# A change to a kernel

A Trainium2 kernel in raw Bass. Each change is traced through the code before it is run; then its result is given, and at the end why.

## The inputs

From the reference program:

~~~python
kernel_name = 'mk_perceiver_d2_seqx_r8_e2c65c'
~~~

The reference program's inputs, by name, type and shape:

~~~text
x: float32 [4, 128, 128]
ctx_1024: float32 [4, 2048, 128]
L0_xattn_Wq: float32 [128, 128]
L0_xattn_bq: float32 [128]
L0_xattn_Wk: float32 [128, 128]
L0_xattn_bk: float32 [128]
L0_xattn_Wv: float32 [128, 128]
L0_xattn_bv: float32 [128]
L0_xattn_Wo: float32 [128, 128]
L0_xattn_bo: float32 [128]
L0_attn_W_in: float32 [128, 512]
L0_attn_conv_w: float32 [256, 1, 4]
L0_attn_conv_b: float32 [256]
L0_attn_W_x: float32 [256, 40]
L0_attn_W_dt: float32 [8, 256]
L0_attn_b_dt: float32 [256]
L0_attn_A_log: float32 [256, 16]
L0_attn_D: float32 [256]
L0_attn_W_out: float32 [256, 128]
L0_ffn_w_gate: float32 [512, 128]
L0_ffn_w_up: float32 [512, 128]
L0_ffn_w_down: float32 [128, 512]
L1_xattn_Wg: float32 [128, 128]
L1_xattn_bg: float32 [128]
L1_xattn_Wo: float32 [128, 128]
L1_xattn_bo: float32 [128]
L1_attn_w_qkv: float32 [384, 128]
L1_attn_w_proj: float32 [128, 128]
L1_attn_b_proj: float32 [128]
L1_attn_rel_bias_table: float32 [32, 16]
L1_ffn_W1: float32 [512, 128]
L1_ffn_b1: float32 [512]
L1_ffn_W2: float32 [128, 512]
L1_ffn_b2: float32 [128]
~~~

## The kernel

This version passes the check below. Parts that the changes do not touch are left out, as marked.

~~~python
from contextlib import ExitStack
import concourse.bass as bass
from concourse import mybir
ALU = mybir.AluOpType
ACT = mybir.ActivationFunctionType
F32 = mybir.dt.float32
BF16 = mybir.dt.bfloat16
AX = mybir.AxisListType.X
P = 128
NB = 4
D = 128
T = NB * P
NH, HD = 16, 8
HG = 4
NG = NH // HG
# ... lines 16 to 33 left out
EARLY = [("x", T), ("ident", P), ("wqT", D), ("wkT", D), ("wvT", D)]
COLS = [("bq", 1), ("bk", 1), ("bv", 1), ("head_mask", HG), ("conv_b", DH), ("b_dt", DH), ("d_skip", DH),
        ("a_log", DH * NS), ("b1", IC), ("bg", 1), ("one_hot", BC), ("woT", D), ("head_rows", D)]
LATE = [("w_in", 4 * P), ("w_x", DH * DBC), ("w_dt", DH * P), ("w_out", DH * D), ("w_gateT", INNER),
        ("w_upT", INNER), ("w_downT", INNER), ("w1T", INNER), ("w2T", INNER), ("wgT", D), ("wo1", D),
        ("wqkvT", 3 * D), ("w_projT", D), ("bias_table", NH), ("bias_hot", 2 * P)]
ROWS = ["bo0", "bo1", "b_proj", "b2"]
LAG = 2
INVERSE, INVERSE_T, VALUES, SCALE, PROJECT, ADD, RSTD, NORM, TURN = 6, 7, 8, 9, 10, 11, 11, 12, 13
def due(t, stage):
    b = (t - stage) // NG
    return b if (t - stage) % NG == 0 and 0 <= b < NB else None
# ... lines 46 to 52 stand in the diff
              (3, 4, [(3, 0), (5, 0)], (4, 0))]
def places(fields):
    at, out = 0, {}
    for name, width in fields:
        out[name] = (at, at + width)
        at += width
    return out, at
def two_layers(nc, early, cols, late, rows, ctx_T, taps, ctx, out):
    st = ExitStack()
    with st:
# ... lines 63 to 72 left out
        rows_sb = sb("rows_sb", [P, len(ROWS), D])
        def E(name):
            return early_sb[:, ea[name][0]:ea[name][1]]
        def C(name, i=0, n=1):
            return cols_sb[:, co[name][0] + i:co[name][0] + i + n]
        def L(name):
            return late_sb[:, la[name][0]:la[name][1]]
        def row(name):
            return rows_sb[:, ROWS.index(name), :]
        ident = E("ident")
        ctx_T_sb = sb("ctx_T_sb", [P, NB, NC, P])
        ctx_sb = sb("ctx_sb", [P, NB, NC, D])
# ... lines 85 to 88 left out
        X += [sb(f"x{i}", [P, NB, D])[:, :, :] for i in range(1, 7)]
        xb = sb("xb", [P, NB, D])
# ... lines 91 to 94 left out
        xn = sb("xn", [P, NB, D])
        xn_T = sb("xn_T", [P, T])
# ... lines 97 to 102 left out
        k_groups = sb("k_groups", [P, NG, T])
# ... lines 104 to 113 left out
        def turn(branch, shape, dt=F32, at=None):
# ... lines 115 to 118 left out
            at = used.get(branch, 0) if at is None else at
            used[branch] = at + words
            assert used[branch] <= REGION, (branch, used[branch])
            flat = region[:, at:at + words]
# ... lines 123 to 129 left out
        wz = turn("heads", [2, HG, NG, HG, HD], at=used["ssm"])
# ... lines 131 to 143 left out
        state = turn("ssm", [3, T], at=loop_at)
        c_sb = turn("ssm", [2, T])
        read = turn("ssm", [3, T])
        skip = turn("skip", [DH, P], at=loop_at + 12 * T)
# ... lines 148 to 155 left out
        q_heads = turn("heads", [HG, T], at=8960)
# ... lines 157 to 167 left out
        q_rnd = turn("swiglu", [NB, D])
        xq = sb("xq", [P, NB, D], BF16)
# ... lines 170 to 189 left out
        p2 = turn("gated", [2, 4, 512])
# ... lines 191 to 206 left out
        bank = [st.enter_context(nc.psum_tensor(f"bank{i}", [P, 512], F32)) for i in range(8)]
        def spread_bank(n):
            return 1 if n == 1 else 0
        def drives_before(k):
            return k - DH * sum(n < k // DH for n in BY_PE)
        def spreads_before(n):
            return n - sum(m < n for m in BY_PE)
        def late_proj(b):
            return bank[b - 2][:, 0:P]
# ... lines 216 to 223 stand in the diff
            return bank[4 if v == 0 and i == 1 else 6]
        def v_tok_at(v):
            return bank[6 if v else 4][:, 2 * P:3 * P]
        names = """taps_in early_in cols_in late_in rows_in bias_out bias_in stored consts ones_set eps_set act_step dve_step
            pool_step w_red w_diag w_all w_scaled w_quant bias_vec bias_sb ln_mv ln_rstd xn xnT xnT_sb x_ready
            xb_ready q_ps q_heads wz kv_ps k_first k_sb vT_sb v_tok_ps v_ps v_sb scores neg_max probs probs_T_ps
            probs_T_sb pv inv_sum invT_ps invT_sb spread_ps o_sb attn proj gates_ps conv_ps w_tap u gate_sb dbc_ps
            bc_hi bc_parts dt_sb dt_ps sp_abs sp_exp dt_base delta delta_rest du du_rest read_last skip a_neg pads k_pads b_ps c_ps c_sb
            decay drive drive_pe b_tok_ps b_tok duT duT_sb du_B state read y y2 out_ps q_mul q_rnd h_mul h_rnd xq q_gate xqT xqT_sb gate_ps up_ps silu
            hid hq hqT hqT_sb down g_ps g_sb g_scores c_gate_ps c_gate row_max shift p2 p2T p2T_sb mix mix_sb
            fin ext ext_ps ext_row rng z_inv z_out xnT_all xq8 hid_ps hid_sb h_round h_clip h_q h_q_last down8""".split()
        S = {n: sem("s_" + n) for n in names}
# ... lines 236 to 238 left out
        def done(ins, name):
            return ins.then_inc(S[name], 1)
        block = st.enter_context(nc.Block())
        @block.sync
        def _(sp_):
# ... lines 244 to 246 left out
            sp_.dma_start(cols_sb[:, :], cols).then_inc(S["cols_in"], 16)
            for b in range(1, NB):
                sp_.dma_start(ctx_T_sb[:, b, :, :], ctx_T[b]).then_inc(ctx_T_in[b], 16)
            sp_.dma_start(rows_sb[:, :, :].rearrange("p r d -> p (r d)"),
                          rows.partition_broadcast(P)).then_inc(S["rows_in"], 16)
# ... lines 252 to 260 left out
            sp_.wait_ge(S["x_ready"], 3 * NB)
            by_query = bass.AP(bias_dram, P - 1, [[REL + 1, P], [P * (REL + 2), NH], [1, P]])
            sp_.dma_start(rel_bias[:, :, :], by_query).then_inc(S["bias_in"], 16)
            for b in (0, 2):
                sp_.wait_ge(S["x_ready"], 5 * NB + b + 1)
# ... lines 266 to 268 left out
        def _(pool):
# ... lines 270 to 284 left out
            def add_bias(i, name):
                pool.wait_ge(S["rows_in"], 16)
                if i:
                    pool.wait_ge(S["x_ready"], NB * i)
                else:
                    pool.wait_ge(S["early_in"], 16)
                done(pool.tensor_tensor(xb[:, :, :], X[i], row(name)[:, None, :].to_broadcast([P, NB, D]), ALU.add),
# ... lines 292 to 295 left out
            for j in range(CONV):
                done(pool.tensor_tensor(w_tap[:, j, :], L("w_in")[:, 0:DH * P], w_tap[:, j, :], ALU.mult), "w_tap")
            pool.wait_ge(S["w_scaled"], 1)
            def quantise_weight(i):
# ... lines 300 to 302 left out
                link(pool.tensor_scalar(w_tmp[:, :], L(w_names[i]), w_inv[:, i:i + 1], ROUND, ALU.mult, ALU.add))
# ... lines 304 to 326 left out
        def _(act):
# ... lines 328 to 332 left out
            def rsqrt_var(i, b):
                act.wait_ge(S["ln_mv"], NB * i + b + 1)
                link(act.activation(lnv[:, b:b + 1], mv[:, b, 1:2], ACT.Ln, bias=eps_col[:, :]))
                done(act.activation(rstd[:, b:b + 1], lnv[:, b:b + 1], ACT.Exp, scale=-0.5), "ln_rstd")
            def copy_xn_T(n, b):
                act.wait_ge(S["xnT"], NB * n + b + 1)
                dst = xn_pad[:, b, CONV - 1:] if n == 1 else xn_T[:, b * P:b * P + P]
                if n == 1:
                    act.wait_ge(S["pads"], 2)
                done(act.activation(dst, turned_xn(n, b), ACT.Copy), "xnT_sb")
            def keys(v):
                act.wait_ge(S["kv_ps"], 2 * v + 2 if v else 1)
                act.wait_ge(S["k_pads"], 1)
                for g in range(NG):
                    rows = slice(32 * g, 32 * g + 32)
                    ins = act.activation(k_groups[rows, g, v * P:v * P + P], bank[6][rows, 0:P], ACT.Identity,
                                         bias=C("bk")[rows, :])
# ... lines 350 to 352 left out
            def values(v):
                act.wait_ge(S["kv_ps"], 2 * v + 2)
                done(act.activation(v_T[:, :], kv_bank(v, 1)[:, P:2 * P], ACT.Identity, bias=C("bv")), "vT_sb")
            def channel_inputs(i):
                b0, b1, conv_at, _ = SSM_GROUPS[i]
                n = (b1 - b0) * P
                for hf in range(DH):
                    shared = conv_at[0][0] == conv_at[1][0]
                    act.wait_ge(S["conv_ps"], DH * i + (DH if shared else hf + 1))
                    at, col = conv_at[hf]
                    done(act.activation(u[:, hf, b0 * P:b1 * P], bank[at][:, col:col + n], ACT.Silu,
                                        bias=C("conv_b", hf)), "u")
            def gates(i):
                b0, b1, _, (gate_bank, at) = SSM_GROUPS[i]
                n = (b1 - b0) * P
                act.wait_ge(S["gates_ps"], i + 1)
                done(act.activation(gate[:, :, b0 * P:b1 * P],
                                    bank[gate_bank][:, at:at + DH * n].rearrange("p (h t) -> p h t", h=DH),
                                    ACT.Silu), "gate_sb")
            def heads_out(v):
                act.wait_ge(S["pv"], v + 1)
                if v >= 1:
# ... lines 375 to 384 stand in the diff
                    if ph == 0 and t % NG == 3 and t // NG + 1 < NB:
                        keys(t // NG + 1)
                    if t < 4 * NB:
                        w = ph * 16 + t
                        v, g = w // NG, t % NG
                        act.wait_ge(S["neg_max"], w + 1)
                        if w >= 4:
                            act.wait_ge(S["probs_T_ps"], w - 3)
# ... lines 393 to 402 left out
                        values(0)
                    if ph == 0 and t % NG == 3 and t // NG + 1 < NB:
                        values(t // NG + 1)
                    if due(t, VALUES) is not None:
                        heads_out(ph * NB + due(t, VALUES))
                    if due(t, RSTD) is not None:
                        rsqrt_var(1 if ph == 0 else 5, due(t, RSTD))
                        if ph == 0 and due(t, RSTD) == NB - 1:
# ... lines 411 to 420 stand in the diff
            rsqrt_var(0, 0)
            rsqrt_var(0, 1)
            copy_xn_T(0, 0)
            rsqrt_var(0, 2)
            copy_xn_T(0, 1)
            rsqrt_var(0, 3)
            act.wait_ge(S["cols_in"], 16)
            keys(0)
            copy_xn_T(0, 2)
            copy_xn_T(0, 3)
            done(act.activation(one_hot_b[:, :], C("one_hot", 0, BC), ACT.Copy), "consts")
            done(act.activation(ident_b[:, :], ident, ACT.Copy), "consts")
            done(act.activation(ident_255[:, :], ident[0:2 * IC, 0:2 * IC], ACT.Copy, scale=INV255), "consts")
            a_rates = a_neg[:, :, :].rearrange("p a n -> p (a n)")
            link(act.activation(a_rates, C("a_log", 0, DH * NS), ACT.Exp))
            done(act.activation(a_rates, a_rates, ACT.Copy, scale=-1.0), "a_neg")
# ... lines 437 to 443 left out
            for hf in range(DH):
                done(act.activation(skip[:, hf, :], ident, ACT.Copy, scale=C("d_skip", hf)), "skip")
            act.wait_ge(S["dbc_ps"], 1)
            done(act.activation(dt_low[96:96 + DTR, :], bank[6][96:96 + DTR, :], ACT.Copy), "dt_sb")
            done(act.activation(bc_parts[:, :], bank[6][0:3 * BC, :], ACT.Copy), "bc_hi")
            act.preload_act_table_set("natural_log_exp_and_others")
            for hf in range(DH):
                act.wait_ge(S["dt_ps"], hf + 1)
                done(act.activation(sp[:, hf, 0, :], bank[4 + hf][:, :], ACT.Abs, bias=C("b_dt", hf)), "sp_abs")
# ... lines 453 to 456 left out
            def copy_c(n):
# ... lines 458 to 460 left out
                done(act.activation(c_sb[:, n % 2, :], bank[2][:, :], ACT.Copy), "c_sb")
            def copy_du_T(hf):
                act.wait_ge(S["duT"], hf + 1)
                done(act.activation(du_T[:, :, hf, :], bank[1][:, :].rearrange("p (b c) -> p b c", b=NB), ACT.Copy),
                     "duT_sb")
            def scale_du(n):
                i = BY_PE.index(n)
# ... lines 468 to 472 left out
                for b in range(NB):
                    ins = act.activation(du_B[:, b].rearrange("p h c -> p (h c)"), du_T[:, b].rearrange("p h c -> p (h c)"),
                                         ACT.Copy, scale=b_tok[:, b, n:n + 1])
                done(ins, "du_B")
            act.wait_ge(S["a_neg"], 1)
            for k in range(NS * DH):
# ... lines 479 to 488 left out
                if k == 0:
                    copy_c(0)
                    act.wait_ge(S["b_tok_ps"], 1)
                    done(act.activation(b_tok[:, :, :].rearrange("p b n -> p (b n)"), bank[5][:, 0:NB * NS], ACT.Copy),
# ... lines 493 to 497 left out
            for b in range(NB):
                rsqrt_var(2, b)
# ... lines 500 to 504 left out
            def copy_xq_T(b):
                act.wait_ge(S["xqT"], b + 1)
                done(act.activation(xq_T[:, b * P:b * P + P], turned_xq(b), ACT.Copy), "xqT_sb")
# ... lines 508 to 515 left out
            def copy_hq_T(b):
                act.wait_ge(S["hqT"], b + 1)
                done(act.activation(hq_T[:, b].rearrange("p c t -> p (c t)"),
                                    bank[5 + b % 2][:, 0:256].bitcast(BF16), ACT.Copy), "hqT_sb")
# ... lines 520 to 536 left out
            def copy_g(b):
                act.wait_ge(S["g_ps"], b + 1)
                done(act.activation(g_T[:, b * P:b * P + P], bank[4 + b % 2][:, b * P:b * P + P], ACT.Copy),
                     "g_sb")
            rsqrt_var(3, 0)
            rsqrt_var(3, 1)
            copy_xn_T(2, 0)
            rsqrt_var(3, 2)
            copy_g(0)
            rsqrt_var(3, 3)
            copy_xn_T(2, 1)
            copy_xn_T(2, 2)
            copy_xn_T(2, 3)
# ... lines 550 to 552 left out
            def copy_mix(b):
                act.wait_ge(S["mix"], 4 * (b + 1))
                if b >= 2:
                    act.wait_ge(S["fin"], b - 1)
                done(act.activation(mix_T[:, b % 2, :], bank[6][:, (b % 2) * P:(b % 2) * P + P], ACT.Copy), "mix_sb")
            for b in range(NB):
                act.wait_ge(S["shift"], b + 1)
                for g in range(4):
                    if g == 1 and b >= 1:
                        copy_mix(b - 1)
                    if b >= 2:
# ... lines 564 to 575 stand in the diff
            heads_out(2 * NB - 1)
            rsqrt_var(5, 2)
            rsqrt_var(5, 3)
            act.preload_act_table_set("gelu_and_others")
            for b in (2, 3):
                act.wait_ge(S["xn"], 5 * NB + b + 1)
                done(act.activation(X[5][:, b, :], late_proj(b), ACT.Copy), "x_ready")
            act.wait_ge(S["z_out"], 1)
            for c in range(IC):
                act.wait_ge(S["hid_ps"], c + 1)
                done(act.activation(h_T[:, c, :], bank[c][:, :], ACT.Gelu, scale=zs[:, 0, 5:6],
                                    bias=C("b1", c)), "hid_sb")
# ... lines 588 to 593 left out
            for b in (1, 3):
                act.wait_ge(S["x_ready"], 5 * NB + b + 1)
                act.dma_start(out[b], X[6][:, b, :]).then_inc(S["stored"], 16)
        @block.vector
        def _(dve):
# ... lines 599 to 609 left out
            def moments(i, b):
                if i:
                    dve.wait_ge(S["x_ready"], NB * (i - 1) + b + 1)
                link(dve.bn_stats(stats[:, b, :], X[i][:, b, :]))
                done(dve.bn_aggr(mv[:, b, :], stats[:, b, :]), "ln_mv")
            def normed(i, b):
                dve.wait_ge(S["ln_rstd"], NB * i + b + 1)
                done(dve.tensor_scalar(xn[:, b, :], X[i][:, b, :], mv[:, b, 0:1], rstd[:, b:b + 1],
                                       ALU.subtract, ALU.mult), "xn")
# ... lines 619 to 626 left out
            def reduce_weight(i):
                dve.wait_ge(S["late_in"], 16)
                done(dve.tensor_reduce(w_red[:, i:i + 1], L(w_names[i]), AX, ALU.add if i < 3 else ALU.max,
                                       apply_absolute_value=True), "w_red")
            def weight_sums():
                dve.wait_ge(S["bias_vec"], 1)
                done(dve.tensor_copy(bias_vec[:, :], bank[6][0:NH, 2 * P:4 * P]), "bias_sb")
                link(dve.tensor_reduce(w_pair[:, :], bank[6][0:2, P:2 * P], AX, ALU.max))
                link(dve.tensor_scalar(w_scale[:, 0:3], bank[6][:, 0:3], 1.0 / (INNER * D), 1e-5, ALU.mult, ALU.max))
                done(dve.tensor_scalar(w_diag[:, :], ident[0:2, 0:2], w_pair[:, 0:1], None, ALU.mult), "w_diag")
            def weight_inverses():
                dve.wait_ge(S["w_all"], 1)
# ... lines 639 to 645 stand in the diff
                    if ph == 0:
# ... lines 647 to 653 stand in the diff
                dve.wait_ge(S["probs_T_ps"], w + 1)
                if w // NG >= 2:
                    dve.wait_ge(S["pv"], w // NG - 1)
                done(dve.tensor_copy(probs_T[:, w % (2 * NG)].rearrange("p h k -> p (h k)"),
                                     bank[3 + w % 2][:, :]), "probs_T_sb")
            def scaled(v):
                dve.wait_ge(S["o_sb"], v + 1)
                dve.wait_ge(S["spread_ps"], v + 1)
# ... lines 662 to 678 left out
            def attention(ph):
                i_out = 1 if ph == 0 else 5
                for t in range(STEPS[ph]):
                    if t < 4 * NB:
# ... lines 683 to 690 left out
                            if w >= 4:
                                dve.wait_ge(S["probs"], w - 3)
                            done(dve.tensor_reduce(neg_max[:, w % 4, :], src, AX, ALU.max, negate=True), "neg_max")
                        else:
                            dve.wait_ge(S["bias_in"], 16)
                            dve.wait_ge(S["probs"], w - 2)
                            for j in range(HG):
                                ins = dve.tensor_tensor_reduce(neg_biased[:, t % 3, j, :], src[:, j, :],
# ... lines 699 to 705 stand in the diff
                        dve.wait_ge(S["v_ps"], 1)
# ... lines 707 to 712 stand in the diff
                        scaled(ph * NB + due(t, SCALE))
                    if due(t, ADD) is not None:
                        b = due(t, ADD)
                        v = ph * NB + b
                        dve.wait_ge(S["proj"], v + 1)
                        dve.wait_ge(S["xb_ready"], 1 if ph == 0 else 3)
                        done(dve.tensor_tensor(X[i_out][:, b, :], bank[5][:, 2 * P:3 * P], xb[:, b, :], ALU.add),
                             "x_ready")
                        moments(i_out, b)
                    if due(t, NORM) is not None:
                        normed(i_out, due(t, NORM))
# ... lines 724 to 748 left out
            def affine_bounds(i, w):
                z = zs[:, i, :]
                at = mark(dve.tensor_scalar(z[:, 7:8], rng[:, i, 1:2], z[:, 1:2], 255.0, ALU.mult, ALU.mult))
                done(dve.tensor_tensor(z[:, 5:6], z[:, 0:1], w_scale[:, w:w + 1], ALU.mult), "z_out")
                after(at)
# ... lines 754 to 760 left out
            done(dve.memset(k_groups[:, :, :].rearrange("p g k -> p (g k)"), 0.0), "k_pads")
            dve.wait_ge(S["early_in"], 16)
            moments(0, 0)
            moments(0, 1)
            normed(0, 0)
            moments(0, 2)
            normed(0, 1)
            moments(0, 3)
            queries(0, 0)
            normed(0, 2)
            normed(0, 3)
# ... lines 772 to 777 left out
            for hf in range(DH):
                dve.wait_ge(S["sp_abs"], hf + 1)
                ins = dve.tensor_scalar(du[:, hf, :], bank[4 + hf][:, :], C("b_dt", hf), 0.0, ALU.add, ALU.max)
# ... lines 781 to 797 left out
            for k in range(NS * DH):
# ... lines 799 to 804 left out
                if k // DH in BY_PE:
                    dve.wait_ge(S["drive_pe"], DH * BY_PE.index(k // DH) + k % DH + 1)
# ... lines 807 to 823 left out
            for b in range(NB):
                dve.wait_ge(S["out_ps"], b + 1)
                done(dve.tensor_tensor(X[2][:, b, :], bank[b][:, 0:P], X[1][:, b, :], ALU.add), "x_ready")
                moments(2, b)
            def token_steps(src, size, step, inv, mul, pair, ready, between=()):
                cols = slice(2 * pair, 2 * pair + 2)
                between = list(between) + [None] * 3
                at = mark(dve.tensor_reduce(size[:, cols], src[:, cols, :], AX, ALU.max, apply_absolute_value=True))
                if between[0]:
                    between[0]()
                after(at)
                at = mark(dve.tensor_scalar(step[:, cols], size[:, cols], 1e-5, None, ALU.max))
                if between[1]:
                    between[1]()
                after(at)
                at = mark(dve.reciprocal(inv[:, cols], step[:, cols]))
                if between[2]:
                    between[2]()
                after(at)
                done(dve.tensor_scalar(mul[:, cols], inv[:, cols], 127.0, None, ALU.mult), ready)
            normed(2, 0)
            normed(2, 1)
            dve.wait_ge(S["xn"], 2 * NB + 2)
            token_steps(xn, q_abs, q_step, q_inv, q_mul, 0, "q_mul",
                        [lambda: normed(2, 2), lambda: normed(2, 3)])
# ... lines 849 to 874 left out
            for b in range(NB):
                dve.wait_ge(S["down"], b + 1)
                done(dve.scalar_tensor_tensor(X[3][:, b, :], bank[7 if b % 2 else 0][:, 0:D], h_out[:, b:b + 1],
                                              X[2][:, b, :], ALU.mult, ALU.add), "x_ready")
                moments(3, b)
                if b:
                    normed(3, b - 1)
            normed(3, NB - 1)
# ... lines 883 to 890 left out
            def finish_gated(b):
                dve.wait_ge(S["p2"], 4 * b + 4)
                link(dve.tensor_reduce(sums[:, b:b + 1], part_sum[:, b, :], AX, ALU.add))
                link(dve.reciprocal(inv[:, b:b + 1], sums[:, b:b + 1]))
                dve.wait_ge(S["fin"], b + 1)
                dve.wait_ge(S["xb_ready"], 2)
                done(dve.scalar_tensor_tensor(X[4][:, b, :], bank[7][:, 128 + (b % 2) * P:256 + (b % 2) * P],
                                              inv[:, b:b + 1], xb[:, b, :], ALU.mult, ALU.add), "x_ready")
# ... lines 899 to 902 left out
            dve.wait_ge(S["c_gate"], 1)
            shifts(0)
            for b in range(NB):
                for g in range(4):
                    w = 4 * b + g
                    dve.wait_ge(S["p2T"], w + 1)
                    if w >= 4:
                        dve.wait_ge(S["mix"], w - 3)
# ... lines 911 to 927 stand in the diff
                link(dve.bn_stats(stats[:, b, :], late_proj(b)))
                done(dve.bn_aggr(mv[:, b, :], stats[:, b, :]), "ln_mv")
            def late_normed(b):
                dve.wait_ge(S["ln_rstd"], 5 * NB + b + 1)
                done(dve.tensor_scalar(xn[:, b, :], late_proj(b), mv[:, b, 0:1], rstd[:, b:b + 1],
                                       ALU.subtract, ALU.mult), "xn")
            turned_probs(8 * NB - 2)
            inverse(2 * NB - 1)
            normed(5, 1)
# ... lines 937 to 984 left out
            for b in range(NB):
                dve.wait_ge(S["down8"], b + 1)
                done(dve.scalar_tensor_tensor(X[6][:, b, :], bank[3 + b][:, 0:D], zs[:, 1, 5:6], xb[:, b, :],
                                              ALU.mult, ALU.add), "x_ready")
        @block.tensor
        def _(pe):
            def mm(dst, lhsT, rhs, start=True, stop=True):
                return pe.matmul(dst, lhsT, rhs, start=start, stop=stop)
# ... lines 993 to 999 stand in the diff
                    else:
                        pe.wait_ge(S["w_scaled"], 1)
                        pe.wait_ge(S["xnT_sb"], NB * n + b)
                elif b >= 2:
                    pe.wait_ge(S["xnT_sb"], NB * n + b - 1)
                if n == 0 and b == 0:
                    pe.wait_ge(S["wz"], HG)
                done(pe.transpose(turned_xn(n, b), xn[:, b, :], ident), "xnT")
            def keep_warm(n, at):
                for _ in range(n):
                    mm(bank[at][:, 0:2 * P], ones[:, :].bitcast(BF16)[:, 0:P], ones[:, :].bitcast(BF16))
            def keys_values(v, i):
# ... lines 1012 to 1015 left out
                for j in range(HG):
                    pe.wait_ge(ctx_T_rest_in if v == 0 and j >= HG // 2 else ctx_T_in[v], 16)
                    for g in range(NG):
                        ins = mm(kv_bank(v, i)[32 * g:32 * g + 32, i * P:i * P + P],
                                 wz[:, i, j, g].rearrange("p k d -> p (k d)"),
                                 ctx_T_sb[:, v, NG * j + g, :], j == 0, j == HG - 1)
                done(ins, "kv_ps")
# ... lines 1023 to 1026 left out
            def weight_sums():
# ... lines 1028 to 1031 left out
                mm(bank[6][:, 0:3], ones[:, :], w_red[:, 0:3])
                pe.transpose(bank[6][0:2, P:2 * P], w_red[:, 3:5], ident)
                done(mm(bank[6][0:NH, 2 * P:4 * P], L("bias_table")[0:NBUCKET, :], L("bias_hot")[0:NBUCKET, :]), "bias_vec")
            def spread_maxima():
                pe.wait_ge(S["w_diag"], 1)
                done(mm(bank[6][:, 8:10], ones[0:2, :], w_diag[:, :]), "w_all")
            def channels(i, part):
                b0, b1, conv_at, (gate_bank, at) = SSM_GROUPS[i]
                n = (b1 - b0) * P
                pe.wait_ge(S["xnT_sb"], NB + b1)
                if part == "gates":
                    for hf in range(DH):
                        ins = mm(bank[gate_bank][:, at + hf * n:at + hf * n + n],
                                 L("w_in")[:, (DH + hf) * P:(DH + hf + 1) * P], xn_pad[:, b0:b1, CONV - 1:])
# ... lines 1046 to 1049 left out
                for j in range(CONV):
                    ins = mm(bank[conv_bank][:, col:col + n], w_tap[:, j, part * P:part * P + P],
                             xn_pad[:, b0:b1, j:j + P], j == 0, j == CONV - 1)
                done(ins, "conv_ps")
            def self_queries_keys(b0, b1):
                cols = slice(b0 * P, b1 * P)
                pe.wait_ge(S["xnT_sb"], 3 * NB + b1)
                if b0:
                    pe.wait_ge(S["q_heads"], NB + b0)
# ... lines 1059 to 1064 stand in the diff
                    ins = mm(bank[7][:, b * P:b * P + P], xn_T[:, b * P:b * P + P], L("wqkvT")[:, 2 * D:3 * D])
                done(ins, "v_ps")
            def turn_probs(w):
                pe.wait_ge(S["probs"], w + 1)
                if w >= 2:
                    pe.wait_ge(S["probs_T_sb"], w - 1)
                if w == 1:
                    pe.wait_ge(S["v_sb"], 1)
                for j in range(HG):
                    ins = pe.transpose(bank[3 + w % 2][:, j * P:j * P + P], probs[:, w % 4, j, :], ident)
                done(ins, "probs_T_ps")
            def turn_inverse(ph, b):
# ... lines 1077 to 1084 left out
                if ph == 0 and b >= 2:
                    pe.wait_ge(S["xnT_sb"], NB + 1)
                done(pe.transpose(sums_bank(v)[0:NH, 0:P], inv_sum[:, v % 2, :], ident), "invT_ps")
            def heads(ph, b):
# ... lines 1089 to 1091 left out
                pe.wait_ge(S["q_heads"], (ph + 1) * NB)
                if v == 2 * NB - 1:
                    pe.wait_ge(S["o_sb"], v)
                elif b >= 1:
                    pe.wait_ge(S["x_ready"], (0 if ph == 0 else 4 * NB) + b)
                for j in range(HG):
                    for g in range(NG):
                        ins = mm(bank[5][32 * g:32 * g + 32, 0:P],
# ... lines 1100 to 1102 left out
            def spread_inverse(ph, b):
                v = ph * NB + b
                pe.wait_ge(S["invT_sb"], v + 1)
                done(mm(sums_bank(v)[:, P:2 * P], C("head_rows", 0, D)[0:NH, :], inv_T[:, :]), "spread_ps")
            def attention(ph):
                w_o = C("woT", 0, D) if ph == 0 else L("w_projT")
                for t in range(STEPS[ph]):
                    if t < 4 * NB:
                        b, g = t // NG, t % NG
                        if ph == 0 and t < NG - 1:
                            pe.wait_ge(S["k_first"], t + 1)
# ... lines 1114 to 1125 stand in the diff
                        pe.wait_ge(S["wz"], 2 * HG)
                        keys_values(0, 1)
                    if ph == 0 and t == 1:
                        pe.wait_ge(S["xnT_sb"], NB)
                        done(mm(bank[5][:, P:T], E("wqT"), xn_T[:, P:T]), "q_ps")
                    if ph == 0 and t % NG in (1, 2) and t // NG + 1 < NB:
                        keys_values(t // NG + 1, t % NG - 1)
                    if 0 <= t - LAG < 4 * NB:
# ... lines 1134 to 1138 left out
                    if due(t, INVERSE_T) is not None:
                        turn_inverse(ph, due(t, INVERSE_T))
                    if due(t, VALUES) is not None:
                        heads(ph, due(t, VALUES))
                        spread_inverse(ph, due(t, VALUES))
                    if ph == 0 and due(t, TURN) is not None:
                        turn_xn(1, 1, due(t, TURN))
                    if ph == 0:
# ... lines 1147 to 1155 stand in the diff
                        v = ph * NB + due(t, PROJECT)
                        pe.wait_ge(S["attn"], v + 1)
                        done(mm(bank[5][:, 2 * P:3 * P], attn_T[:, v % 2, :], w_o), "proj")
                    if ph == 0 and t == WEIGHTS + 5:
                        weight_sums()
                    if ph == 0 and t == WEIGHTS + 6:
                        spread_maxima()
            pe.wait_ge(S["ones_set"], 1)
# ... lines 1164 to 1166 left out
            turn_xn(0, 0, 0)
            turn_xn(0, 0, 1)
            pe.wait_ge(S["xnT_sb"], 1)
            done(mm(bank[5][:, 0:P], E("wqT"), xn_T[:, 0:P]), "q_ps")
# ... lines 1171 to 1174 left out
            for i, (b0, b1, _, _) in enumerate(SSM_GROUPS):
                cols = slice(b0 * P, b1 * P)
                for hf in range(DH):
                    pe.wait_ge(S["u"], DH * i + hf + 1)
                    ins = mm(bank[6][0:DBC, cols], L("w_x")[:, hf * DBC:(hf + 1) * DBC], u[:, hf, cols],
# ... lines 1180 to 1182 left out
            for hf in range(DH):
                done(mm(bank[4 + hf][:, :], L("w_dt")[96:96 + DTR, hf * P:hf * P + P], dt_low[96:96 + DTR, :]), "dt_ps")
# ... lines 1185 to 1187 left out
            def spread_b(n):
# ... lines 1189 to 1194 left out
                if n not in BY_PE:
                    done(mm(bank[spread_bank(n)][:, :], one_hot_b[0:3 * BC, n:n + 1].to_broadcast([3 * BC, P]),
                            bc_parts[:, :]), "b_ps")
            def spread_c(n):
                if n >= 1:
                    pe.wait_ge(S["c_sb"], n)
                done(mm(bank[2][:, :], one_hot_b[0:3 * BC, NS + n:NS + n + 1].to_broadcast([3 * BC, P]),
                        bc_parts[:, :]), "c_ps")
            def tokens_of_b():
                pe.wait_ge(S["dt_base"], 1)
                for b in range(NB):
                    for hf in range(DH):
                        ins = mm(bank[5][:, b * NS:b * NS + NS], u[:, hf, b * P:b * P + P],
                                 L("w_x")[:, hf * DBC:hf * DBC + NS], hf == 0, hf == DH - 1)
# ... lines 1209 to 1217 left out
            def drive(k):
                n, hf = k // DH, k % DH
                pe.wait_ge(S["du_B"], BY_PE.index(n) + 1)
# ... lines 1221 to 1230 left out
            for hf in range(DH):
                mm(bank[6 + hf][:, :], skip[:, hf, :], u[:, hf, :], True, False)
            for k in range(NS * DH):
# ... lines 1234 to 1248 left out
                done(mm(bank[6 + hf][:, :], ident, read[:, k % 3, :], False, n == NS - 1), "y")
            for hf in range(DH):
                pe.wait_ge(S["y2"], hf + 1)
                for b in range(NB):
                    ins = mm(bank[b][:, 0:P], y2[:, hf, b * P:b * P + P],
                             L("w_out")[:, hf * D:hf * D + D], hf == 0, hf == DH - 1)
# ... lines 1255 to 1261 left out
            def gate_up(b):
# ... lines 1263 to 1266 left out
                done(mm(bank[1 + b % 2][:, :], xq_T[:, b * P:b * P + P], wq[0][:, :]), "gate_ps")
                if b >= 2:
                    pe.wait_ge(S["hid"], b - 1)
                done(mm(bank[3 + b % 2][:, :], xq_T[:, b * P:b * P + P], wq[1][:, :]), "up_ps")
# ... lines 1271 to 1278 left out
            def down(b):
                pe.wait_ge(S["w_quant"], 3)
                pe.wait_ge(S["hqT_sb"], b + 1)
                if b >= 2:
                    pe.wait_ge(S["x_ready"], 2 * NB + b - 1)
                for c in range(IC):
                    ins = mm(bank[7 if b % 2 else 0][:, 0:D], hq_T[:, b, c, :], wq[2][:, c * P:c * P + P],
# ... lines 1286 to 1306 left out
            def gated_queries(b):
                pe.wait_ge(S["xnT_sb"], 2 * NB + b + 1)
                if b >= 2:
                    pe.wait_ge(S["g_sb"], b - 1)
                done(mm(bank[4 + b % 2][:, b * P:b * P + P], L("wgT"), xn_T[:, b * P:b * P + P]), "g_ps")
            def gated_scores(b, g):
                if b >= 1:
                    pe.wait_ge(S["p2"], 4 * (b - 1) + g + 1)
                done(mm(bank[g][:, :], g_T[:, b * P:b * P + P],
                        ctx_T_sb[:, b, 4 * g:4 * g + 4, :].rearrange("p c k -> p (c k)")), "g_scores")
            def mix(b, g):
                w = 4 * b + g
                pe.wait_ge(ctx_in[b], 16)
                pe.wait_ge(S["p2T_sb"], w + 1)
                if g == 0 and b >= 1:
                    pe.wait_ge(S["mix_sb"], b)
                for c in range(4):
                    ins = mm(bank[6][:, (b % 2) * P:(b % 2) * P + P], ctx_sb[:, b, HG * c + g, :], p2_T[:, w % 4, c, :],
                             g == 0 and c == 0, g == 3 and c == 3)
                done(ins, "mix")
            def project_mix(b):
                pe.wait_ge(S["mix_sb"], b + 1)
                if b >= 1:
                    pe.wait_ge(S["x_ready"], 3 * NB + b)
                else:
                    pe.wait_ge(S["c_gate"], 1)
                done(mm(bank[7][:, 128 + (b % 2) * P:256 + (b % 2) * P], mix_T[:, b % 2, :], L("wo1")), "fin")
            turn_xn(3, 2, 0)
            gated_queries(0)
            pe.wait_ge(S["g_sb"], 1)
            pe.wait_ge(S["x_ready"], 2 * NB + 3)
            for g in range(4):
                gated_scores(0, g)
                if g == 1:
                    for b in range(1, NB):
                        turn_xn(3, 2, b)
            pe.wait_ge(S["xnT_sb"], 3 * NB)
            for b in range(NB):
                ins = mm(bank[7][:, b:b + 1], xn_T[:, b * P:b * P + P], C("bg"))
# ... lines 1346 to 1349 left out
            for b in range(NB):
                for g in range(4):
                    w = 4 * b + g
                    pe.wait_ge(S["p2"], w + 1)
                    if w >= 2:
                        pe.wait_ge(S["p2T_sb"], w - 1)
                    for c in range(4):
                        ins = pe.transpose(bank[4 + w % 2][:, c * P:c * P + P], p2[:, b % 2, g, c * P:c * P + P], ident)
                    done(ins, "p2T")
                    if b + 1 < NB:
                        gated_scores(b + 1, g)
                    if g >= 2:
# ... lines 1362 to 1373 stand in the diff
                pe.wait_ge(S["xb_ready"], 3)
                pe.wait_ge(S["neg_max"], 8 * NB)
                mm(late_proj(b), ident, xb[:, b, :], True, False)
                pe.wait_ge(S["attn"], v + 1)
                done(mm(late_proj(b), attn_T[:, v % 2, :], L("w_projT"), False, True), "proj")
            def turn_last_xn(b):
                pe.wait_ge(S["xn"], 5 * NB + b + 1)
                ins = pe.transpose(bank[6][:, b * P:b * P + P], xn[:, b, :], ident)
                if b == NB - 1:
                    done(ins, "xnT_all")
            def extremes(i):
# ... lines 1385 to 1388 left out
                done(mm(bank[7][:, 256:256 + 2 * IC], ext_row[:, i:i + 1].to_broadcast([2 * IC, P]), ident_255[:, :]),
# ... lines 1390 to 1404 left out
            pe.wait_ge(S["x_ready"], 5 * NB)
            pe.wait_ge(S["w_quant"], 5)
            for c in range(IC):
                done(mm(bank[c][:, :], wq[3][:, c * P:c * P + P], xq_T[:, :]), "hid_ps")
            extremes(1)
            for i, c in enumerate((0, 1, IC - 1, 2)):
# ... lines 1411 to 1414 left out
                for b in range(NB):
                    ins = mm(bank[3 + b][:, 0:D], h_q[:, c, b * P:b * P + P], wq[4][:, c * P:c * P + P],
# ... lines 1417 to 1431 left out
def packed(inputs):
    import numpy as np
    a = {k: np.asarray(v) for k, v in inputs.items()}
    def rows_of(m, at=0):
        out = np.zeros((P, m.shape[1]), np.float32)
        out[at:at + m.shape[0]] = m
# ... lines 1438 to 1442 left out
    head_mask = np.zeros((P, HG), np.float32)
    one_hot = np.zeros((P, BC), np.float32)
    for p in range(P):
        head_mask[p, p // HD % HG] = HD ** -0.5
        if p < 3 * BC:
            one_hot[p, p % BC] = 1.0
    head_rows = np.zeros((P, D), np.float32)
# ... lines 1450 to 1455 left out
    cols = {"bq": col(a["L0_xattn_bq"]), "bk": col(a["L0_xattn_bk"]), "bv": col(a["L0_xattn_bv"]), "head_mask": head_mask,
# ... lines 1457 to 1460 left out
    late = {"w_in": a["L0_attn_W_in"], "w_x": by_chunk(w_x), "w_dt": rows_of(a["L0_attn_W_dt"], 96),
            "w_out": by_chunk(a["L0_attn_W_out"]), "w_gateT": a["L0_ffn_w_gate"].T, "w_upT": a["L0_ffn_w_up"].T,
            "w_downT": by_chunk(a["L0_ffn_w_down"].T), "w1T": a["L1_ffn_W1"].T, "w2T": by_chunk(a["L1_ffn_W2"].T),
            "wgT": a["L1_xattn_Wg"].T, "wo1": a["L1_xattn_Wo"], "wqkvT": a["L1_attn_w_qkv"].T,
            "w_projT": a["L1_attn_w_proj"].T, "bias_table": rows_of(a["L1_attn_rel_bias_table"]), "bias_hot": buckets()}
    rows = [a[n] for n in ("L0_xattn_bo", "L1_xattn_bo", "L1_attn_b_proj", "L1_ffn_b2")]
    context = a["ctx_1024"]
    return {
        "early": np.ascontiguousarray(np.concatenate([early[n] for n, _ in EARLY], 1)),
        "cols": np.ascontiguousarray(np.concatenate([cols[n] for n, _ in COLS], 1)),
        "late": np.ascontiguousarray(np.concatenate([late[n] for n, _ in LATE], 1)),
        "rows": np.ascontiguousarray(np.concatenate(rows)),
        "ctx_T": np.ascontiguousarray(context.reshape(NB, P, NG, HG, D).transpose(0, 4, 3, 2, 1).reshape(NB, D, NC, P)),
# ... lines 1474 to 1476 left out
def kernel(**inputs):
# ... lines 1478 to 1482 left out
    out = nc.dram_tensor("out", (NB, P, D), F32, kind="ExternalOutput").ap()
# ... lines 1484 to 1486 left out
~~~

## The check

Each version is built for the chip and then run in the instruction-level simulator with its race detector on. The run must end, and the outputs must be finite and agree with the reference within bounds. A version can fail by a data race, a semaphore race, a deadlock, NaN or inf, wrong values, a read of memory that it has not written, or a refusal by the build. The simulator fills memory that was never written with NaN and refuses most reads of bytes that still belong to an earlier tile.

## Change 1, to the kernel above

~~~diff
--- before.py
+++ after.py
@@ -46,7 +46,7 @@
 STEPS = NG * (NB - 1) + TURN + 1, 4 * NB
 BY_PE = tuple(range(5, NS, 2))
 WEIGHTS = 9
-LAST_TURN, LAST_QK = 2, 6
+LAST_TURN, LAST_QK = 3, 5
 CHANNELS = {17: [(0, 0)], 18: [(0, 1)], 23: [(0, "gates"), (1, "gates")], 25: [(1, 0), (1, 1)]}
 FILLS = {"early_in": 20, "bc_parts": 16, "hidden": 12, "hidden_rest": 12, "swiglu_out": 4}
 SSM_GROUPS = [(0, 2, [(0, 0), (0, 2 * P)], (1, 0)), (2, 3, [(2, 0), (2, P)], (2, 2 * P)),
@@ -216,8 +216,12 @@
         def sums_bank(v):
             return bank[2 if v == 2 * NB - 1 else 7]
         def turned_xn(n, b):
-            at = bank[[7 - b % 2 * 4, 6 if b else 7, 5 + b % 2, 7 if b == 3 else b][n]]
+            at = bank[[7 - b % 2 * 4, 6 if b else 7, 5 + b % 2, 7 if b >= 2 else 0][n]]
             return at[:, 3 * P:4 * P] if n == 1 else at[:, b * P:b * P + P]
+        def self_query_at(b):
+            return bank[5][:, b * P:b * P + P] if b else bank[1][:, 0:P]
+        def self_key_at(b):
+            return bank[6][:, b * P:b * P + P] if b else bank[2][:, 0:P]
         def turned_xq(b):
             return bank[0 if b % 2 else 7][:, 0:P // 2].bitcast(BF16)
         def kv_bank(v, i):
@@ -375,10 +379,10 @@
                     act.wait_ge(S["attn"], v)
                 done(act.activation(o_T[:, :], bank[5][:, 0:P], ACT.Copy), "o_sb")
             def self_keys(b):
-                act.wait_ge(S["kv_ps"], 2 * NB + 1 + b // (NB - 1))
+                act.wait_ge(S["kv_ps"], 2 * NB + 1 + min(b, 2))
                 for g in range(NG):
                     rows = slice(32 * g, 32 * g + 32)
-                    ins = act.activation(k_groups[rows, g, b * P:b * P + P], bank[6][rows, b * P:b * P + P], ACT.Copy)
+                    ins = act.activation(k_groups[rows, g, b * P:b * P + P], self_key_at(b)[rows, :], ACT.Copy)
                 done(ins, "k_sb")
             def attention(ph):
                 for t in range(STEPS[ph]):
@@ -411,10 +415,16 @@
                             act.preload_act_table_set("silu_and_others")
                     if ph == 0 and due(t, TURN) is not None:
                         copy_xn_T(1, due(t, TURN))
-                    if ph == 1 and t in (1, 4, LAST_QK + 1):
-                        self_keys((1, 4, LAST_QK + 1).index(t) + 1)
+                    if ph == 1 and t == 0:
+                        copy_mix(NB - 1)
+                        rsqrt_var(4, NB - 2)
+                    if ph == 1 and t == 1:
+                        rsqrt_var(4, NB - 1)
+                    if ph == 1 and t in (2, LAST_QK + 1, LAST_QK + 2):
+                        self_keys((2, LAST_QK + 1, LAST_QK + 2).index(t) + 1)
                     if ph == 1 and t == LAST_TURN:
-                        copy_xn_T(3, NB - 1)
+                        copy_xn_T(3, 2)
+                        copy_xn_T(3, 3)
             act.preload_act_table_set("natural_log_exp_and_others")
             act.wait_ge(S["early_in"], 16)
             act.wait_ge(S["eps_set"], 1)
@@ -564,12 +574,13 @@
                         act.wait_ge(S["p2T"], 4 * (b - 2) + g + 1)
                     done(act.activation(p2[:, b % 2, g, :], bank[g][:, :], ACT.Exp, bias=shift[:, b:b + 1],
                                         accum_out=part_sum[:, b, g:g + 1]), "p2")
-                if b >= 1:
+                    if b == NB - 1 and g == 1:
+                        act.wait_ge(S["xnT"], 3 * NB + 2)
+                        copy_xn_T(3, 0)
+                    if b == NB - 1 and g == 2:
+                        copy_xn_T(3, 1)
+                if 1 <= b < NB - 1:
                     rsqrt_var(4, b - 1)
-            copy_mix(NB - 1)
-            for b in range(NB - 1):
-                copy_xn_T(3, b)
-            rsqrt_var(4, NB - 1)
             self_keys(0)
             attention(1)
             heads_out(2 * NB - 2)
@@ -639,7 +650,7 @@
                 link(dve.tensor_scalar(w_scale[:, 3:5], bank[6][:, 8:10], INV127, 1e-8, ALU.mult, ALU.max))
                 done(dve.reciprocal(w_inv[:, :], w_scale[:, :]), "w_scaled")
             def queries(ph, b):
-                dve.wait_ge(S["q_ps"], (2 if b else 1) if ph == 0 else 3 + b // (NB - 1))
+                dve.wait_ge(S["q_ps"], (2 if b else 1) if ph == 0 else 3 + min(b, 2))
                 dve.wait_ge(S["cols_in"], 16)
                 cols = slice(b * P, b * P + P)
                 for j in range(HG):
@@ -647,7 +658,7 @@
                         ins = dve.tensor_scalar(q_heads[:, j, cols], bank[5][:, cols], C("bq"), C("head_mask", j),
                                                 ALU.add, ALU.mult)
                     else:
-                        ins = dve.tensor_scalar(q_heads[:, j, cols], bank[5][:, cols], C("head_mask", j), None,
+                        ins = dve.tensor_scalar(q_heads[:, j, cols], self_query_at(b), C("head_mask", j), None,
                                                 ALU.mult)
                 done(ins, "q_heads")
             def turned_probs(w):
@@ -699,7 +710,7 @@
                                                                rel_bias[:, HG * g + j, :], -1.0, HIGHEST,
                                                                ALU.add, ALU.min, neg_max[:, w % 4, j:j + 1])
                             done(ins, "neg_max")
-                    query_steps = (2, 3, 4) if ph == 0 else (1, 3, LAST_QK + 1)
+                    query_steps = (2, 3, 4) if ph == 0 else (2, LAST_QK + 1, LAST_QK + 2)
                     if t in query_steps:
                         queries(ph, query_steps.index(t) + 1)
                     if ph == 1 and t in (LAST_TURN + 2, LAST_TURN + 3):
@@ -707,6 +718,15 @@
                         for b in range(2):
                             b += 2 * (t - LAST_TURN - 2)
                             done(place_values(b, bank[7][:, b * P:b * P + P]), "v_sb")
+                    if ph == 1 and t == 0:
+                        finish_gated(NB - 2)
+                        moments(4, NB - 2)
+                    if ph == 1 and t == 1:
+                        normed(4, NB - 2)
+                        finish_gated(NB - 1)
+                        moments(4, NB - 1)
+                    if ph == 1 and t == 2:
+                        normed(4, NB - 1)
                     if 0 <= t - LAG < 4 * NB:
                         turned_probs(ph * 16 + t - LAG)
                     if due(t, SCALE) is not None:
@@ -911,17 +931,15 @@
                     done(dve.tensor_copy(p2_T[:, w % 4].rearrange("p c q -> p (c q)"), bank[4 + w % 2][:, :]), "p2T_sb")
                     if b + 1 < NB:
                         maximum(b + 1, g)
-                    if g == 2 and b >= 1:
+                    if g == 2 and 1 <= b < NB - 1:
                         finish_gated(b - 1)
                         moments(4, b - 1)
+                    if b == NB - 1 and g == 1:
+                        queries(1, 0)
                 if b + 1 < NB:
                     shifts(b + 1)
-                if b >= 1:
+                if 1 <= b < NB - 1:
                     normed(4, b - 1)
-            finish_gated(NB - 1)
-            moments(4, NB - 1)
-            queries(1, 0)
-            normed(4, NB - 1)
             attention(1)
             def late_moments(b):
                 dve.wait_ge(S["proj"], NB + b + 1)
@@ -993,7 +1011,10 @@
             def turn_xn(i, n, b):
                 pe.wait_ge(S["xn"], NB * i + b + 1)
                 if n == 3:
-                    pe.wait_ge(S["p2"] if b < 3 else S["x_ready"], 4 * NB)
+                    if b >= 2:
+                        pe.wait_ge(S["x_ready"], 4 * NB)
+                    else:
+                        pe.wait_ge(S["p2"], 4 * (NB - 1) + 1)
                 elif n == 1:
                     if b == 0:
                         pe.wait_ge(S["attn"], 2)
@@ -1059,6 +1080,13 @@
                     pe.wait_ge(S["k_sb"], NB + b0)
                 done(mm(bank[5][:, cols], L("wqkvT")[:, 0:D], xn_T[:, cols]), "q_ps")
                 done(mm(bank[6][:, cols], L("wqkvT")[:, D:2 * D], xn_T[:, cols]), "kv_ps")
+            def self_first_query():
+                pe.wait_ge(S["xnT_sb"], 3 * NB + 1)
+                pe.wait_ge(S["p2"], 4 * NB - 2)
+                done(mm(self_query_at(0), L("wqkvT")[:, 0:D], xn_T[:, 0:P]), "q_ps")
+            def self_first_key():
+                pe.wait_ge(S["p2"], 4 * NB - 1)
+                done(mm(self_key_at(0), L("wqkvT")[:, D:2 * D], xn_T[:, 0:P]), "kv_ps")
             def self_values():
                 pe.wait_ge(S["xnT_sb"], 4 * NB)
                 for b in range(NB):
@@ -1114,12 +1142,20 @@
                         else:
                             pe.wait_ge(S["k_sb"], ph * NB + b + 1)
                         pe.wait_ge(S["q_heads"], ph * NB + b + 1)
+                        if ph == 1 and t == 0:
+                            pe.wait_ge(S["xnT_sb"], 3 * NB + 2)
                         if t >= 3:
                             pe.wait_ge(S["probs" if ph == 0 else "neg_max"], ph * 16 + t - 2)
                         for j in range(HG):
                             ins = mm(bank[t % 3][:, j * P:j * P + P],
                                      q_heads[:, j, b * P:b * P + P], k_groups[:, g, b * P:b * P + P])
                         done(ins, "scores")
+                    if ph == 1 and t == 0:
+                        mix(NB - 1, 2)
+                        mix(NB - 1, 3)
+                    if ph == 1 and t == 1:
+                        project_mix(NB - 1)
+                        self_queries_keys(1, 2)
                     if ph == 0 and t == 0:
                         turn_xn(0, 0, 2)
                         turn_xn(0, 0, 3)
@@ -1147,9 +1183,10 @@
                         for group, part in CHANNELS.get(t, ()):
                             channels(group, part)
                     if ph == 1 and t == LAST_TURN:
-                        turn_xn(4, 3, NB - 1)
+                        turn_xn(4, 3, 2)
+                        turn_xn(4, 3, 3)
                     if ph == 1 and t == LAST_QK:
-                        self_queries_keys(NB - 1, NB)
+                        self_queries_keys(2, NB)
                     if ph == 1 and t == LAST_TURN + 1:
                         self_values()
                     if due(t, PROJECT) is not None:
@@ -1362,12 +1399,16 @@
                         mix(b, g - 2)
                     if g == 1 and b >= 1:
                         project_mix(b - 1)
-                mix(b, 2)
-                mix(b, 3)
-            for b in range(NB - 1):
-                turn_xn(4, 3, b)
-            project_mix(NB - 1)
-            self_queries_keys(0, NB - 1)
+                    if b == NB - 1 and g == 0:
+                        turn_xn(4, 3, 0)
+                        turn_xn(4, 3, 1)
+                    if b == NB - 1 and g == 1:
+                        self_first_query()
+                    if b == NB - 1 and g == 2:
+                        self_first_key()
+                if b < NB - 1:
+                    mix(b, 2)
+                    mix(b, 3)
             attention(1)
             def late_project(b):
                 v = NB + b
~~~

### Trace

1. The hunks, in order.
- `LAST_TURN, LAST_QK = 3, 5`.
- `turned_xn(3, b)`: bank 0 for blocks 0 and 1, bank 7 for 2 and 3. Block 0 query and key products go to bank 1 and bank 2, columns 0:128.
- ACT: `self_keys` count and source; inside phase 1, `copy_mix(3)` and `rsqrt_var(4,2)` at t=0, `rsqrt_var(4,3)` at t=1, keys at t=2, 6, 7, copies 2 and 3 at t=3; copies 0 and 1 inside gated block 3.
- DVE: `queries` count and source, query steps 2, 6, 7; `finish_gated`, `moments` and `normed` of blocks 2 and 3 at t=0 to 2; `queries(1,0)` in gated block 3.
- PE: `turn_xn` waits; `self_first_query` and `self_first_key`; a wait `xnT_sb >= 14` at t=0; `mix(3,2)`, `mix(3,3)`, `project_mix(3)` and `self_queries_keys(1,2)` moved into t=0 and t=1.

2. Names. `copy_mix`, `finish_gated`, `mix` and `project_mix` are called in `attention` but defined later in the same engine function. Those branches need `ph == 1`, and `attention(1)` is called after the definitions, so the closures resolve.

3. Transposes into bank 0. PE at b=3, g=0 runs `turn_xn(4,3,0)` and `(4,3,1)`, waiting for `xn` 17 and 18 and `p2 >= 13`. `p2` 13 is the exponential that reads bank 0 for b=3, g=0; the DVE maximum of that bank precedes `shift` 4, which that exponential awaits. `xn` 17 and 18 come from `normed(4,0)` and `normed(4,1)` at the ends of DVE blocks 1 and 2, fed by `rsqrt_var(4, b - 1)` for b=1, 2. Both exist before block 3. Bank 0 is free and the operands are written.

4. Can ACT collide with the second transpose while reading the first? `act.wait_ge(S["xnT"], 3 * NB + 2)` is 14, so both transposes have finished before `copy_xn_T(3,0)`. The read of `copy_xn_T(3,1)` must be over before PE writes the first scores in bank 0; the added `xnT_sb >= 14` there covers that read. The overwritten `xn_T` columns had earlier PE readers only, and the Trainium skill's tensor engine page says matmuls complete in program order, so `xnT` 14 covers them.

5. Bank 1. `self_first_query` waits `xnT_sb >= 13` and `p2 >= 14`, the exponential of bank 1. It raises `q_ps` from 2 to 3; `queries(1,0)` asks `3 + min(0,2)` = 3. Scores at t=1 overwrite bank 1 after `q_heads >= 5`, signalled by the last of the four reads. Bank 2: `p2 >= 15` frees it, `kv_ps` goes 8 to 9, and `self_keys(0)` asks 9; its `k_sb` 5 gates every score, t=2 in bank 2 included.

6. Is there a cycle in gated block 3? ACT after `p2` 14 waits `xnT` 14, which PE issues after only `p2` 13. PE at g=1 runs `project_mix(2)`, needing `mix_sb` 3 (ACT at g=1, before exponential 14) and `x_ready` 14 (DVE `finish_gated(1)` in block 2). It then needs `xnT_sb` 13, which ACT gives after 14. DVE at g=1 copies p2T first, then awaits `q_ps` 3; PE does not need later DVE work before that product. Each wait points to earlier work.

7. Early write of `q_heads`. It sits in the shared `region` at 8960, 4·512 = 2048 words, under "heads", while `p2` under "gated" is still live. `p2` is 2·4·512 = 4096 words, taken from the branch's running offset. The remaining gated allocations are among the omitted lines, so exact extents cannot be summed. A probs tile would raise the same issue, since ACT may write it at t=0 while `mix(3,2)` still reads `p2_T`. What is printed puts `wz`, another heads tile, at `used["ssm"]`, above the ssm tiles allocated so far, with `q_heads` fixed at 8960; `p2_T` by its indices is another 4·4·128 = 2048 words, 6144 together. No printed overlap appears; this remains the main uncertainty.

8. Moved mix. `mix(3,0)` and `mix(3,1)` run at g=2 and 3, parts 2 and 3 after the first scores. Bank 6 gets no other start flag in between: the products and transposes go to banks 0, 2 and 5. `mix(3,3)` waits `p2T_sb` 16. ACT at t=0 runs `copy_mix(3)` at `mix` 16, giving `mix_sb` 4. DVE at t=0 runs `finish_gated(2)` with `fin` 3 (already issued), giving `x_ready` 15 and `ln_mv` 19. ACT `rsqrt_var(4,2)` asks 19.

9. PE at t=1: `project_mix(3)` waits `mix_sb` 4 and `x_ready` 15, so the DVE read of bank 7 columns 128:256 is over before columns 256:384 are written. `self_queries_keys(1,2)` then writes bank 5 and bank 6 columns 128:256. Bank 6 128:256 held mix 3; `mix_sb` 4, just waited on, closes that. Bank 5 held p2T of w=15; `p2T_sb` 16 was waited on at t=0. Counts become `q_ps` 4 and `kv_ps` 10, matching `min(1,2)`.

10. DVE at t=1: `normed(4,2)` asks `ln_rstd` 19 (ACT t=0), then `finish_gated(3)` asks `fin` 4 (PE t=1), giving `x_ready` 16 and `ln_mv` 20. ACT at t=1 gives `ln_rstd` 20; DVE at t=2 runs queries on `q_ps` 4 and `normed(4,3)`, giving `xn` 20. `xb` is not replaced early: `add_bias` waits `x_ready` of NB·i, 16 for the attention bias.

11. PE at t=2 turns w=16 into bank 3: `probs` 17 follows exponential `p2` 16 in ACT order, and that one read bank 3. At t=3 `turn_xn(4,3,2)` and `(4,3,3)` wait `xn` 19 and 20 and `x_ready` 16, so bank 7 columns 256:512 are free of `finish_gated(3)`. Might PE write block 3 of bank 7 while ACT copies block 2? `copy_xn_T(3,2)` asks only `xnT` 15, the first transpose.

12. Following that: transpose 16 writes bank 7 columns 384:512 while ACT may read columns 256:384 of the same bank and quadrants. The two are adjacent on PE, and no printed line holds transpose 16 behind copy 15: `turn_xn` for b=3 waits `x_ready` 16 and `xn` 20. Does `xn` 20 precede transpose 15 anyway? It may come after `xn` 19, and even when both are ready, transpose 16 follows at once, while ACT must first see semaphore 15. The first pair was guarded by an explicit wait for 14; here the ACT lines are `copy_xn_T(3, 2)` then `copy_xn_T(3, 3)` with no wait for 16 first. The PSUM page calls disjoint columns of one bank and quadrant a collision when two engines access them together.

13. Do other paths use this pattern? `turned_xn(0,b)` alternates banks 7 and 3, and `turned_xn(2,b)` banks 5 and 6, which keeps neighbours apart; blocks 1 to 3 of n=1 share bank 6 but wait: the `elif b >= 2` and n=1 branches show `xnT_sb` guards, such as `NB * n + b`. So bank sharing is guarded elsewhere and in bank 0 here. The t=3 pair is not ordered.

14. Remaining: `self_values` at t=4 waits `xnT_sb` 16; `self_queries_keys(2,4)` at t=5 waits `q_heads` 6 and `k_sb` 6, giving 5 and 11 as asked at t=6 and 7; heads at t=8 wait `q_heads` 8. These close.

15. Weighing: counts, values and progress hold. The first fault is the bank 7 pair at t=3, an ACT read beside an unordered PE write. The forecast is a data race of the PSUM bank kind; the region layout of step 7 is the lesser doubt.

Verdict before the run: it fails with a data race (chance of passing: 27 in 100).

### Result

The version failed with a data race.

~~~text
PsumBankConflict: PSUM bank conflict (core 0): Activation READ(bank7) and the earlier PE WRITE(bank7) both use PSUM bank 7, partitions 0-31, and nothing orders them: the earlier instruction is PE instruction #820 and engine Activation is only synchronized with PE instructions through #819.
Prior Instruction I-3383 :  PE Matmult wait:S[s_x_ready]>=16 out=[dt.float32@bank7_set+384:[[512, 128], [1, 128]]] in=[dt.float32@early_sb_set+512:[[1024, 128], [1, 128]], dt.float32@xn_set+384:[[512, 128], [1, 128]]] start_tensor_calc=True stop_tensor_calc=True is_transpose=True tile_size=(128, 128) tile_position=(0, 0)  update:S[s_xnT]++1
Current Instruction I-842 : ACT Activation wait:S[s_xnT]>=15 out=[dt.float32@xn_T_set+256:[[512, 128], [1, 128]]] in=[dt.float32@bank7_set+256:[[512, 128], [1, 128]], 0, 1, 0] func=ActivationFunctionType.Copy  update:S[s_xnT_sb]++1
~~~

## Trying a fix

Step 12 found this fault. PE #820 is the block 3 transpose at bank 7 offset 384, released by `s_x_ready` 16; the ACT copy at offset 256 waits only for `s_xnT` 15, so #819. The copies need a wait for 16 first.

~~~diff
--- before.py
+++ after.py
@@ -424,4 +424,5 @@
                         self_keys((2, LAST_QK + 1, LAST_QK + 2).index(t) + 1)
                     if ph == 1 and t == LAST_TURN:
+                        act.wait_ge(S["xnT"], 4 * NB)
                         copy_xn_T(3, 2)
                         copy_xn_T(3, 3)
~~~

With `xnT` 16 both bank 7 transposes are complete before either ACT read, and `self_values` overwrites the bank only after `xnT_sb` 16. No cycle arises: transpose 16 needs `xn` 20 and `x_ready` 16, whose ACT inputs come at t=1 or earlier. No count or space changes. The remaining risk is a later hidden fault, in the value placement or the shifted query steps of left-out lines; it looks modest. Chance of passing: 86 in 100.

The patched version passed the check.

The pass confirms that the added wait orders the reported pair and brings no deadlock, and that no later fault was hidden behind it; nothing was run on a chip. The patch cures the fault. It gives up the overlap of the copy of block 2 with the transpose of block 3, and keeps the rest of the change. No other printed place needs the same wait: the pair in bank 0 already has one for `xnT` 14.

## Why change 1 failed

The rule is the PSUM page's in the Trainium skill: two engines may not access the same bank and 32-partition quadrant at once, even at disjoint columns. The simulator checks it by ordering.

Before the change `7 if b == 3 else b` gave each block of `turned_xn(3, b)` its own bank, so none of these four copies shared a bank with the next of these transposes.

On a chip, not run here, an overlap would raise `PSUM_COLLISION` and mostly give wrong read data, by that page.

The trace in hindsight. The forecast was right. Steps 11 and 12 decided it, with the ACT wait of 15 against the unheld transpose 16 in bank 7.

Step 7 rested on left-out region lines, and the `add_bias` order in step 10 rested partly on left-out calls. The patched version changes none of that layout or order, so its pass settles both doubts, and the cycle question of step 6, in the simulator only.

To carry over. When a change moves two TensorE writes into one PSUM bank and quadrant and another engine reads the first, check that this reader waits for the second write as well, or that the second write waits for that reader. Accesses by two engines to disjoint columns of a bank and quadrant still collide when they overlap in time.
